# A change to a kernel

A Trainium2 kernel in raw Bass. Each change is traced through the code before it is run; then its result is given, and at the end why.

## The inputs

From the reference program:

~~~python
kernel_name = 'mk_gnn_resnorm_d2_gnn_r8_81a827'
~~~

The reference program's inputs, by name, type and shape:

~~~text
x: float32 [6250, 128]
src: int32 [100000]
dst: int32 [100000]
edge_attr_128: float32 [100000, 128]
edge_type_100: int32 [100000]
L0_gnn_fc_w: float32 [512, 128]
L0_gnn_attn: float32 [100, 4, 128]
L1_gnn_W: float32 [128, 128]
L1_gnn_b: float32 [128]
L1_gnn_a1_w: float32 [128]
L1_gnn_a1_b: float32 [1]
L1_gnn_a2_w: float32 [128]
L1_gnn_a2_b: float32 [1]
~~~

## The kernel

This version passes the check below. Parts that the changes do not touch are left out, as marked.

~~~python
from contextlib import ExitStack
import concourse.bass as bass
from concourse import mybir
ALU = mybir.AluOpType
ACT = mybir.ActivationFunctionType
AX = mybir.AxisListType
F32 = mybir.dt.float32
BF16 = mybir.dt.bfloat16
I32 = mybir.dt.int32
U16 = mybir.dt.uint16
F16 = mybir.dt.float16
P = 128
N = 6250
E = 100000
NP = P * -(-N // P)
BN = 122
BMUL, BSHIFT = 2149, 18
NS = -(-N // BN)
NX = NS * BN
NLAST = N - (NS - 1) * BN
PMAIN = 112
CHUNKS = [(q, min(q + 8, NS)) for q in range(0, NS, 8)]
HC = 4
HCHUNKS = NS // HC
TG = 4
GE = TG * P
G0 = 4 * -(-E // (4 * GE))
EP = G0 * GE
T0 = G0 * TG
HALF = T0 // 2
# ... lines 31 to 33 left out
W = 64
NREL, NH = 100, 4
D4 = NH * P
SLOTS = 4
S1 = 8
LAG = 3
AHEAD = 5
HROW = P + 2
HX = P + 3
OROW = P + 1
BIG = 1.0e30
SLOPE0, SLOPE1, EPS = 0.2, 0.01, 1e-5
J = 32
PARTS3 = 3
RSLOTS = 4
RLAG = 3
CH = -(-T1 // P)
TS = CH * P * P
TRASH = 2 * TS
MAX_PASSES = max(-(-NP // W), GE // J)
PASS_IN = 16 * TG * G0 // SLOTS
PASS_SC = 16 * G0 // SLOTS
def build(nc, x, x_t, e, src_pg, dst_pg, dst_g, rel_g, fcT, attn, WT, Wn, b, a1, a1b, a2, a2b, out):
    with ExitStack() as ctx:
        def sb(name, shape, dt=F32):
            return ctx.enter_context(nc.sbuf_tensor(name, shape, dt))
        def sem(name):
            return ctx.enter_context(nc.semaphore(name))
        def sems(name, n):
            return [sem(f"{name}{i}") for i in range(n)]
        base_dram = nc.dram_tensor("base_dram", (2, G0), I32).ap()
        table = nc.dram_tensor("sorted_edges", (TRASH + NS * J, 1), F32).ap()
        h_dram = nc.dram_tensor("h_rows", (NX, HROW), F32).ap()
        loc_dram = nc.dram_tensor("sorted_sources", (TS // GE, GE), BF16).ap()
# ... lines 68 to 78 left out
        neg_big = sb("neg_big", [P, 1])
# ... lines 80 to 122 left out
        o_all = arena[:, h_end:o_end]
        o_sb = arena[0:BN, h_end:o_end].rearrange("p (b k) -> p b k", b=NS + 1)
        xn = arena[0:BN, o_end:o_end + NS * P].rearrange("p (b k) -> p b k", b=NS)
        accT = sb("accT", [P, max(NP + W, NX)])
# ... lines 127 to 153 left out
        sm = sb("sm", [P, TG, 2])
        top = sb("top", [P, 2])
        top_old = sb("top_old", [P, 2])
        dm = sb("dm", [P, 4])
        decay = sb("decay", [P, 4])
        el = sb("el", [P, 2, TG])
        ed = sb("ed", [P, 2, TG])
        pr = sb("pr", [P, 2, TG])
# ... lines 162 to 167 left out
        w_flat = w_sb[:, :, :, :].rearrange("p a b k -> p (a b k)")
        tab = w_flat[:, 0:2 * CH * P].rearrange("p (s k) -> p s k", s=2)
        tab_sum = e_sb[:, :, :, :].rearrange("p s u k -> p (s u k)")[:, 0:CH * P]
        src_i, dst_i = [w_flat[:, j * T0:(j + 1) * T0].bitcast(I32) for j in range(2)]
        mT = w_flat[:, 0:GE].bitcast(BF16).rearrange("p (s k) -> p s k", s=2)
        pen = w_flat[:, 2 * GE:4 * GE].rearrange("p (s k) -> p s k", s=2)
        row_room = [e_sb[:, :, :, :].rearrange("p s u k -> p (s u k)")[:, j * TG * HROW:(j + 1) * TG * HROW]
                    for j in range(3)] + [msg[:, :, :, :].rearrange("p s u k -> p (s u k)")[:, 0:TG * HROW]]
        hg = [xg[:, k, :, :] for k in range(SLOTS)] + [r.rearrange("p (u k) -> p u k", u=TG) for r in row_room]
# ... lines 177 to 182 left out
        loc_row = z[:, 1, :, :].rearrange("p a k -> p (a k)").bitcast(BF16).rearrange("p (s k) -> p s k", s=RSLOTS)
# ... lines 184 to 186 left out
        spots = [f.rearrange("p (u k) -> p u k", u=TG)
                 for f in (z_flat[:, 0:GE], z_flat[:, GE:2 * GE], w_flat[:, GE:2 * GE], hs_flat[:, GE:2 * GE])]
        junk = hs[:, :, :].rearrange("p a k -> p (a k)")[:, 0:GE]
# ... lines 190 to 192 left out
        both = z_flat[:, 0:CH * P].bitcast(I32)
# ... lines 194 to 198 left out
        before = accT[0:NS, 2 * GE:2 * GE + T0]
# ... lines 200 to 204 left out
        FP = [ctx.enter_context(nc.psum_tensor(f"FP{i}", [P, 2, 512], F32)) for i in range(2)]
        WP = [ctx.enter_context(nc.psum_tensor(f"WP{i}", [P, 512], F32)) for i in range(2)]
        def turned(q):
            return FP[q // HC % 2][0:BN, 0, q % HC * P:(q % HC + 1) * P]
        def h_raw(q):
            bank = (FP[q // HC % 2][0:BN, 1, :], WP[q // HC % 2][0:BN, :])[q % HC // 2]
            return bank[:, q % 2 * HX:(q % 2 + 1) * HX]
        EPS_T = ctx.enter_context(nc.psum_tensor("EP", [P, 512], F32))
        AP_ = ctx.enter_context(nc.psum_tensor("AP", [P, 512], F32))
        s_load = sem("s_load")
        xt_in = sem("xt_in")
        acc_free = sem("acc_free")
        acc_zero = sem("acc_zero")
# ... lines 218 to 304 left out
        max_step = sem("max_step")
# ... lines 306 to 308 left out
        s1_ready = sem("s1_ready")
# ... lines 310 to 315 left out
        pen_ready = sem("pen_ready")
        v_done = sem("v_done")
        m_ready = sem("m_ready")
        decay_ready = sem("decay_ready")
        sm_done = sem("sm_done")
        ed_ready = sem("ed_ready")
        pr_ready = sem("pr_ready")
        sm_read = sem("sm_read")
# ... lines 324 to 326 left out
        st_ready = sem("st_ready")
        s_out = sem("s_out")
        NLOADS = 14
        def pass_count(eng):
            eng.wait_ge(s_passes, 1)
            return eng.value_load(passes[0:1, 0:1], min_val=1, max_val=MAX_PASSES)
        def group_count(eng):
            eng.wait_ge(s_count, 1)
            return eng.value_load(more_groups[0:1, 0:1], min_val=0, max_val=G1 - G1_LEAST)
        def meet(eng, p):
            eng.sem_inc(pass_end, 1)
            eng.wait_ge(pass_go, p + 1)
            eng.sem_inc(meet_turn, 1)
# ... lines 340 to 368 left out
            def group(g, k, lead):
                if not lead:
                    sp.wait_ge(f_done, 2 * (g - SLOTS + 1))
                sp.dma_start(e_sb[:, k % SLOTS, :, :],
                             e[bass.ds(g * P, P), :].rearrange("p (u k) -> p u k", u=TG)).then_inc(e_in[k % SLOTS], 16)
                if k >= 2 or not lead:
                    sp.wait_ge(rel_absd, g - 1)
                sp.dma_start(rel_sb[:, k % 2, :],
                             rel_g[bass.ds(g, 1), :].to_broadcast([NREL, GE])).then_inc(rel_in[k % 2], 16)
# ... lines 378 to 394 left out
            def sources(g, k, lead):
                if not lead:
                    sp.wait_ge(mT_ready, g - RSLOTS + 1)
                sp.dma_start(loc_row[:, k % RSLOTS, :],
                             loc_dram[bass.ds(g, 1), :].to_broadcast([P, GE])).then_inc(loc_in[k % RSLOTS], 16)
# ... lines 400 to 431 left out
            def group(g, k, lead):
                pool.wait_ge(pk_ready, g + 1)
                if not lead:
                    pool.wait_ge(x_added, g - SLOTS + 1)
                pool.sem_inc(pool_turn, 1)
                for u in range(TG):
                    pool.indirect_dma_start(xg[:, k, u, 0:P], None, x[:, :], bass.IndirectOffsetOnAxis(
                        ap=pks[:, k, u:u + 1], axis=0)).then_inc(xg_in[k], 16)
            def scatter(g, k, lead):
                pool.wait_ge(r_copied, 2 * g + 2)
                if k:
                    pool.wait_ge(sc_in[k - 1], PASS_SC * p + 16 + (g - k) * 4)
                elif not lead:
                    pool.wait_ge(sc_in[SLOTS - 1], PASS_SC * p + g * 4)
                pool.sem_inc(pool_turn, 1)
                pool.indirect_dma_start(table[:, :], bass.IndirectOffsetOnAxis(ap=ridx[:, k:k + 1], axis=0),
                                        runs[:, k, :], None).then_inc(sc_in[k], 16)
# ... lines 449 to 469 left out
            def group1(g, k, lead):
                pool.wait_ge(i1_ready, g + 1)
                if not lead:
                    pool.wait_ge(o_done, g - S1 + 1)
                pool.sem_inc(pool_turn, 1)
                for u in range(TG):
                    pool.indirect_dma_start(hg[k][:, u, :], None, h_dram[:, :], bass.IndirectOffsetOnAxis(
                        ap=idx1[:, k, u:u + 1], axis=0)).then_inc(g_in[k], 16)
# ... lines 478 to 491 left out
        def _(act):
            act.wait_ge(s_const, 2)
            act.wait_ge(s_pk, 1)
            def numbers(g, k, lead):
                if not lead:
                    act.wait_ge(xg_in[k], PASS_IN * p + 16 * TG + (g - k - SLOTS) * 16)
                nc.scalar.activation(pks[:, k, :], pk[:, bass.ds(g, 1), :].rearrange("p o k -> p (o k)"),
                                     ACT.Copy).then_inc(pk_ready, 1)
            def relation(g, k, lead):
                act.wait_ge(rel_in[k % 2], 16 + (g - k % 2) * 8)
                if not (lead and k == 0):
                    act.wait_ge(rel_ready, g)
                nc.scalar.activation(rel_abs[:, :], rel_sb[:, k % 2, :], ACT.Abs,
                                     bias=neg_col[0:NREL, :]).then_inc(rel_absd, 1)
                act.wait_ge(rel_absd, g + 1)
                if k >= 2 or not lead:
                    act.wait_ge(w_done, TG * (g - 1))
                nc.scalar.activation(rel_oh[:, k % 2, :], rel_abs[:, :], ACT.Relu, bias=1.0,
                                     scale=-1.0).then_inc(rel_ready, 1)
            def copy(g, k, lead, u):
                act.wait_ge(w_done, TG * g + u + 1)
                if u % 2 == 0 and not (lead and 2 * k + u // 2 < 2):
                    act.wait_ge(z_done, 2 * g + u // 2 - 1)
                nc.scalar.activation(w_sb[:, u // 2, u % 2, :], WP[u % 2][:, :], ACT.Copy).then_inc(w_copied, 1)
            def blocks(g, k, lead):
                if k >= 2 or not lead:
                    act.wait_ge(r_done, g - 1)
                for u in range(TG):
                    ins = nc.scalar.activation(boh[:, k % 2, u, :],
                                               onehot[:, :, bass.ds(g * TG + u, 1)].rearrange("p b o -> p (b o)"),
                                               ACT.Identity, bias=0.0, scale=pay[:, bass.ds(g * TG + u, 1)])
                ins.then_inc(boh_ready, 1)
            def compact(g, k, lead):
                act.wait_ge(r_done, g + 1)
                if not lead:
                    act.wait_ge(sc_in[k], PASS_SC * p + 16 + (g - k - SLOTS) * 4)
                nc.scalar.activation(runs[:, k, :], EPS_T[0:NS, 0:J], ACT.Copy).then_inc(r_copied, 1)
                nc.scalar.activation(ridx[:, k:k + 1], spot_i[:, bass.ds(g, 1)], ACT.Copy).then_inc(r_copied, 1)
            def step(g, k, lead, left=SLOTS):
                blocks(g, k, lead)
                copy(g, k, lead, 0)
                copy(g, k, lead, 1)
                if left > 1:
                    relation(g + 1, (k + 1) % SLOTS, lead and k < SLOTS - 1)
                copy(g, k, lead, 2)
                if left > 2:
                    numbers(g + 2, (k + 2) % SLOTS, lead and k < SLOTS - 2)
                copy(g, k, lead, 3)
                compact(g, k, lead)
# ... lines 541 to 556 left out
            for c in range(HCHUNKS + 1):
                if c:
                    act.wait_ge(m_rs, c)
                    for q in range(HC * (c - 1), HC * c):
                        nc.scalar.activation(xn[:, q, :], turned(q), ACT.Identity, bias=nmr[:, q:q + 1],
                                             scale=rstd[:, q:q + 1]).then_inc(n_x1, 1)
                if c < HCHUNKS:
                    run = slice(HC * c, HC * (c + 1))
                    act.wait_ge(m_var, c + 1)
                    nc.scalar.activation(rstd[:, run], mv[:, run, 1], ACT.Sqrt, bias=eps_col[0:BN, :]).then_inc(m_std, 1)
                if c == HCHUNKS // 2:
                    act.wait_ge(t_turned, 1)
                    nc.scalar.activation(both[:, 0:4 * P], EPS_T[:, :], ACT.Copy)
                    nc.scalar.activation(both[:, 4 * P:CH * P], AP_[:, 0:(CH - 4) * P], ACT.Copy).then_inc(t_cast, 1)
            act.wait_ge(s_dec, 1)
            def idx(g, k, lead):
                if not lead:
                    act.wait_ge(g_in[k], 16 * TG + (g - k - S1) * 8)
                nc.scalar.activation(idx1[:, k, :], sd[:, bass.ds(g * TG, TG)], ACT.Copy).then_inc(i1_ready, 1)
            def block_s1(g, k, lead):
                if not lead:
                    act.wait_ge(sm_done, g - S1 + 1)
                nc.scalar.activation(mparts[:, k, 0, :], s1_parts[:, bass.ds(g, 1), :].rearrange("p o c -> p (o c)"),
                                     ACT.Copy).then_inc(s1_ready, 1)
            def penalty(g, k, lead):
                act.wait_ge(mT_ready, g + 1)
                if k >= 2 or not lead:
                    act.wait_ge(v_done, g - 1)
                nc.scalar.activation(pen[:, k % 2, :], mT[:, k % 2, :], ACT.Identity, bias=neg_big[:, :],
                                     scale=BIG).then_inc(pen_ready, 1)
            def decays(g, k, lead):
                act.wait_ge(m_ready, g + 1)
                if k >= 4 or not lead:
                    act.wait_ge(st_ready, g - 3)
                nc.scalar.activation(decay[:, k % 4:k % 4 + 1], dm[:, k % 4:k % 4 + 1], ACT.Exp).then_inc(decay_ready, 1)
            def probs(g, k, lead):
                act.wait_ge(ed_ready, g + 1)
                if k >= 2 or not lead:
                    act.wait_ge(h_scaled, TG * (g - 1))
                nc.scalar.activation(pr[:, k % 2, :], ed[:, k % 2, :], ACT.Exp).then_inc(pr_ready, 1)
            def scale(g, k, lead):
                act.wait_ge(pr_ready, g + 1)
                for u in range(TG):
                    nc.scalar.activation(hg[k][:, u, 0:P + 1], hg[k][:, u, 0:P + 1], ACT.Identity, bias=0.0,
                                         scale=pr[:, k % 2, u:u + 1]).then_inc(h_scaled, 1)
            def step1(g, k, lead, last=False):
                if not last:
                    penalty(g + 1, (k + 1) % S1, lead and k < S1 - 1)
                if not (lead and k == 0):
                    probs(g - 1, (k - 1) % S1, lead)
                    scale(g - 1, (k - 1) % S1, lead)
                    decays(g - 1, (k - 1) % S1, lead)
            more = group_count(act)
            tail = act.snap(more + (G1_LEAST - S1))
# ... lines 611 to 613 left out
            for k in range(AHEAD):
                block_s1(k, k, True)
            penalty(0, 0, True)
            for k in range(S1):
                idx(k + AHEAD, (k + AHEAD) % S1, k < S1 - AHEAD)
                block_s1(k + AHEAD, (k + AHEAD) % S1, k < S1 - AHEAD)
                step1(k, k, True)
# ... lines 621 to 625 left out
            for k in range(S1):
                if k < S1 - AHEAD:
                    idx(tail + (k + AHEAD), k + AHEAD, False)
                    block_s1(tail + (k + AHEAD), k + AHEAD, False)
                step1(tail + k, k, False, k == S1 - 1)
            probs(tail + (S1 - 1), S1 - 1, False)
            scale(tail + (S1 - 1), S1 - 1, False)
            decays(tail + (S1 - 1), S1 - 1, False)
            for c, (q0, q1) in enumerate(CHUNKS):
                run = slice(q0, q1)
                act.wait_ge(n_var, c + 1)
                nc.scalar.activation(rstd[:, run], mv[:, run, 1], ACT.Sqrt, bias=eps_col[0:BN, :]).then_inc(n_std, 1)
                act.wait_ge(n_rs, c + 1)
                for q in range(q0, q1, 2):
                    nc.scalar.activation(xn[:, q, :], xn[:, q, :], ACT.Identity, bias=nmr[:, q:q + 1],
                                         scale=rstd[:, q:q + 1]).then_inc(fin_act, 1)
        @block.tensor
        def _(pe):
            for q in range(NS):
                pe.wait_ge(s_oh, q + 1)
                for hf in range(2):
                    mm = pe.matmul(WP[hf][0:NS, 0:HALF], sel[:, NS - 1 - q:2 * NS - 1 - q],
                                   onehot[:, q, hf * HALF:(hf + 1) * HALF], start=(q == 0), stop=(q == NS - 1))
            mm.then_inc(s_cnt, 1)
            pe.wait_ge(s_pad, 1)
            pe.matmul(EPS_T[0:NS, 0:1], tri[0:NS, 0:NS], pad_f[:, :], start=True, stop=True).then_inc(s_bb, 1)
            pe.wait_ge(s_long, 1)
            pe.matmul(AP_[:, 0:NS], ones[0:NS, :], long_diag[:, :], start=True, stop=True).then_inc(s_longd, 1)
            pe.wait_ge(s_ge, 1)
            pe.wait_ge(s_passes, 1)
            pe.matmul(AP_[:, 0:G1], ones[0:NS, :], ge[:, :], start=True, stop=True).then_inc(s_bb, 1)
            pe.wait_ge(s_tb, 1)
            for q in range(NS):
                if q >= 2:
                    pe.wait_ge(s_picked, q - 1)
                for hf in range(2):
                    pe.matmul(FP[q % 2][:, hf, 0:HALF], tri_b[:, :], onehot[:, q, hf * HALF:(hf + 1) * HALF],
                              start=True, stop=False)
                    mm = pe.matmul(FP[q % 2][:, hf, 0:HALF], ident_b[:, q:q + 1].to_broadcast([P, P]),
                                   off[:, hf * HALF:(hf + 1) * HALF], start=False, stop=True)
                mm.then_inc(s_rank, 1)
            pe.matmul(WP[0][:, 0:2], w_out[:, :], a_col[:, :], start=True, stop=True).then_inc(s_wa, 1)
            pe.wait_ge(s_wac, 1)
            pe.matmul(WP[1][:, 0:HX], cen[:, :], wt_sb[:, :], start=True, stop=True).then_inc(s_wcen, 1)
            pe.wait_ge(s_wcc, 1)
            pe.wait_ge(s_const, 2)
# ... lines 672 to 689 left out
            def aggregate(g, k, lead):
                pe.wait_ge(x_added, g + 1)
                pe.wait_ge(doh_ready, g + 1)
                if not (lead and k == 0):
                    pe.wait_ge(acc_done, g)
                for u in range(TG):
                    mm = pe.matmul(AP_[:, 0:W], msg[:, k % 2, u, :], doh[:, k % 2, u, :], start=(u == 0),
                                   stop=(u == TG - 1))
                mm.then_inc(agg_done, 1)
            def compact(g, k, lead):
                pe.wait_ge(joh_ready, g + 1)
                pe.wait_ge(boh_ready, g + 1)
                if not (lead and k == 0):
                    pe.wait_ge(r_copied, 2 * g)
                for u in range(TG):
                    mm = pe.matmul(EPS_T[0:NS, 0:J], boh[:, k % 2, u, :], joh[:, k % 2, u, :],
                                   start=(u == 0), stop=(u == TG - 1))
                mm.then_inc(r_done, 1)
            def group(g, k, lead):
                products(g, k, lead, 0)
                products(g, k, lead, 1)
                if not (lead and k < 2):
                    aggregate(g - 2, (k - 2) % SLOTS, lead)
                products(g, k, lead, 2)
                products(g, k, lead, 3)
                compact(g, k, lead)
# ... lines 716 to 726 left out
            for c in range(HCHUNKS):
# ... lines 728 to 730 left out
                for q in blocks:
                    mm = pe.transpose(turned(q), accT[:, q * BN:(q + 1) * BN], ident[:, :])
                mm.then_inc(n_tr, 1)
                if c >= 2:
                    pe.wait_ge(n_hb, HC * (c - 1))
                for q in blocks:
                    mm = pe.matmul(h_raw(q), accT[:, q * BN:(q + 1) * BN], wt_sb[:, :], start=True, stop=True)
                mm.then_inc(n_h, 1)
                if c == HCHUNKS // 2 - 2:
                    pe.wait_ge(t_sum, 1)
                    for u in range(CH):
                        mm = pe.transpose((EPS_T, AP_)[u // 4][:, u % 4 * P:(u % 4 + 1) * P],
                                          tab_sum[:, u * P:(u + 1) * P], ident[:, :])
                    mm.then_inc(t_turned, 1)
            pe.wait_ge(n_hb, NS)
            pe.wait_ge(t_cast, 1)
            pe.transpose(EPS_T[0:NS, 0:BN], h_sb[:, :, HX - 1], ident[0:BN, 0:BN]).then_inc(n_s1t, 1)
            pe.wait_ge(n_s1c, 1)
            pe.matmul(AP_[:, 0:G1], s1t[:, :], bg[:, :], start=True, stop=True).then_inc(n_s1g, 1)
            pe.wait_ge(l1_ready, 1)
            def rows(g, k, lead):
                pe.wait_ge(g_in[k], 16 * TG + (g - k) * 8)
                if k >= 2 or not lead:
                    pe.wait_ge(v_done, g - 1)
                for u in range(TG):
                    mm = pe.matmul(FP[k % 2][:, 0, u * P:(u + 1) * P], hg[k][:, u, P + 1:P + 2].to_broadcast([P, P]),
                                   ident[:, :], start=True, stop=True)
                mm.then_inc(rows_done, 1)
            def back(g, k, lead):
                pe.wait_ge(m_ready, g + 1)
                pe.wait_ge(s1_ready, g + 1)
                if not (lead and k == 0):
                    pe.wait_ge(sm_read, g)
                for u in range(TG):
                    mm = pe.matmul(EPS_T[:, u * 2 * PARTS3:(u + 1) * 2 * PARTS3], mT[:, k % 2, u * P:(u + 1) * P],
                                   mparts[:, k, :, :].rearrange("p c a -> p (c a)"), start=True, stop=True)
                mm.then_inc(sm_done, 1)
            def attend(g, k, lead):
                pe.wait_ge(spots_ready, g + 1)
                pe.wait_ge(h_scaled, TG * (g + 1))
                if not (lead and k == 0):
                    pe.wait_ge(st_ready, g)
                for u in range(TG):
                    mm = pe.matmul(AP_[:, 0:P + 1], spots[k % 4][:, u, :], hg[k][:, u, 0:P + 1],
                                   start=(u == 0), stop=(u == TG - 1))
                mm.then_inc(o_done, 1)
            def step1(g, k, lead, last=False):
                if not (lead and k < 2):
                    attend(g - 2, (k - 2) % S1, lead)
                if not last:
                    rows(g + 1, (k + 1) % S1, lead and k < S1 - 1)
                back(g, k, lead)
            more = group_count(pe)
            tail = pe.snap(more + (G1_LEAST - S1))
            rows(0, 0, True)
            for k in range(S1):
                step1(k, k, True)
            with pe.Fori(S1, pe.snap(more + (G1_LEAST - 2 * S1 + 1)), S1) as i:
                for k in range(S1):
                    step1(i + k, k, False)
            for k in range(S1):
                step1(tail + k, k, False, k == S1 - 1)
            attend(tail + (S1 - 2), S1 - 2, False)
            attend(tail + (S1 - 1), S1 - 1, False)
        @block.vector
        def _(dve):
            v = nc.vector
            steps = [0]
            def link(ins):
                steps[0] += 1
                ins.then_inc(dve_step, 1)
                dve.wait_ge(dve_step, steps[0])
# ... lines 803 to 828 left out
            link(v.tensor_reduce(bas_f[:, 0, :], dst_win[:, :, :], AX.X, ALU.min))
            v.tensor_tensor(bas_f[:, 1, :], bas_f[:, 1, :], bas_f[:, 0, :], ALU.subtract).then_inc(s_basef, 1)
            link(v.tensor_scalar(bk_i[:, :], src_i[:, :], BMUL, None, ALU.mult))
            link(v.tensor_scalar(bk_i[:, :], bk_i[:, :], BSHIFT, None, ALU.arith_shift_right))
# ... lines 833 to 923 left out
            def window(g, k, lead):
                if k >= 2 or not lead:
                    dve.wait_ge(agg_done, g - 1)
                v.tensor_tensor(doh[:, k % 2, :, :],
                                iota_row[:, 0:W].rearrange("p (o w) -> p o w", o=1).to_broadcast([P, TG, W]),
                                dloc[:, bass.ds(g * TG, TG)].rearrange("p (u o) -> p u o", o=1)
                                .to_broadcast([P, TG, W]), ALU.is_equal).then_inc(doh_ready, 1)
            def records(g, k, lead):
                if not (lead and k < 2):
                    dve.wait_ge(r_done, g - 1)
                v.tensor_tensor(joh[:, k % 2, :, :], iota_row[:, 0:J].rearrange("p (o w) -> p o w", o=1)
                                .to_broadcast([P, TG, J]),
                                rank[:, bass.ds(g * TG, TG)].rearrange("p (u o) -> p u o", o=1)
                                .to_broadcast([P, TG, J]), ALU.is_equal).then_inc(joh_ready, 1)
            def accumulate(g, k, lead):
                r = dve.value_load(base_rep[0:1, bass.ds(g, 1)], min_val=0, max_val=NP)
                dve.wait_ge(agg_done, g + 1)
                if not (lead and k == 0):
                    dve.wait_ge(acc_done, g)
                v.tensor_tensor(accT[:, bass.ds(r, W)], accT[:, bass.ds(r, W)], AP_[:, 0:W],
                                ALU.add).then_inc(acc_done, 1)
            def weigh_pair(g, k, lead, h):
                dve.wait_ge(f_done, 2 * g + h + 1)
                dve.wait_ge(w_copied, TG * g + 2 * h + 2)
                if not (lead and k == 0):
                    dve.wait_ge(y_done, g)
                v.tensor_tensor(z[:, h, :, :], FP[h][:, :, :], w_sb[:, h, :, :], ALU.mult).then_inc(z_done, 1)
            def slope(g, k, lead):
                dve.wait_ge(z_done, 2 * g + 2)
                if not (lead and k == 0):
                    dve.wait_ge(hs_done, g)
                v.scalar_tensor_tensor(y[:, :, :, :], z[:, :, :, :], SLOPE0, z[:, :, :, :], ALU.mult,
                                       ALU.max).then_inc(y_done, 1)
            def halve(g, k, lead):
                dve.wait_ge(y_done, g + 1)
                if not (lead and k == 0):
                    dve.wait_ge(msg_ready, g)
                v.tensor_tensor(hs[:, :, :], y_all[:, :, 0:D4 // 2], y_all[:, :, D4 // 2:D4],
                                ALU.add).then_inc(hs_done, 1)
            def finish(g, k, lead):
                dve.wait_ge(hs_done, g + 1)
                if not (lead and k < 2):
                    dve.wait_ge(agg_done, g - 1)
                v.tensor_tensor(msg[:, k % 2, :, :], hs[:, :, 0:P], hs[:, :, P:2 * P],
                                ALU.add).then_inc(msg_ready, 1)
            def add_x(g, k, lead):
                dve.wait_ge(msg_ready, g + 1)
                dve.wait_ge(xg_in[k], PASS_IN * p + 16 * TG + (g - k) * 16)
                dve.sem_inc(dve_turn, 1)
                v.tensor_tensor(msg[:, k % 2, :, :], msg[:, k % 2, :, :], xg[:, k, :, 0:P],
                                ALU.add).then_inc(x_added, 1)
# ... lines 975 to 1015 left out
            def moments(first, end):
                for q in range(first, end):
                    ins = v.bn_stats(stats[:, q, :], xn[:, q, :])
                link(ins)
                for q in range(first, end):
                    ins = v.bn_aggr(mv[:, q, :], stats[:, q, :])
                ins.then_inc(n_var, 1)
            def rates(n, run):
                dve.wait_ge(n_std, n)
                link(v.reciprocal(rstd[:, run], rstd[:, run]))
                v.scalar_tensor_tensor(nmr[:, run], mv[:, run, 0], -1.0, rstd[:, run], ALU.mult,
                                       ALU.mult).then_inc(n_rs, 1)
            for c in range(HCHUNKS + 1):
                new, old = range(HC * c, HC * (c + 1)), range(HC * (c - 1), HC * c)
                run = slice(HC * (c - 1), HC * c)
                if c:
# ... lines 1032 to 1034 left out
                    v.scalar_tensor_tensor(nmr[:, run], mv[:, run, 0], -1.0, rstd[:, run], ALU.mult,
                                           ALU.mult).then_inc(m_rs, 1)
                if c < HCHUNKS:
                    dve.wait_ge(n_tr, c + 1)
# ... lines 1039 to 1067 left out
            dve.wait_ge(n_s1t, 1)
            v.tensor_copy(s1t[:, 0:BN], EPS_T[0:NS, 0:BN]).then_inc(n_s1c, 1)
            dve.wait_ge(n_s1g, 1)
            v.tensor_copy(WP[0][:, 0:P], iota_row[:, :])
# ... lines 1072 to 1079 left out
            dve.wait_ge(l1_ready, 1)
            def members(g, k, lead):
                dve.wait_ge(loc_in[k % RSLOTS], 16 + (g - k % RSLOTS) * (16 // RSLOTS))
                if k >= 2 or not lead:
                    dve.wait_ge(sm_done, g - 1)
                    dve.wait_ge(pen_ready, g - 1)
                v.tensor_tensor(mT[:, k % 2, :], loc_row[:, k % RSLOTS, :], WP[1][:, 0:1].to_broadcast([P, GE]),
                                ALU.is_equal).then_inc(mT_ready, 1)
            def update(g, k, lead):
                r = dve.value_load(blk_i[0:1, bass.ds(g, 1)], min_val=0, max_val=NS * OROW)
                dve.wait_ge(o_done, g + 1)
                dve.wait_ge(decay_ready, g + 1)
                if not (lead and k == 0):
                    dve.wait_ge(st_ready, g)
                now = k % SLOTS
                v.scalar_tensor_tensor(o_all[:, bass.ds(r, OROW)], o_all[:, bass.ds(r, OROW)], decay[:, now:now + 1],
                                       AP_[:, 0:OROW], ALU.mult, ALU.add).then_inc(st_ready, 1)
            back_parts = EPS_T[:, 0:2 * TG * PARTS3].rearrange("p (u c a) -> p u c a", c=2, a=PARTS3)
            def edge_parts(g, k, lead):
                dve.wait_ge(sm_done, g + 1)
                v.tensor_reduce(sm[:, :, :], back_parts, AX.X, ALU.add).then_inc(sm_read, 1)
            def edge_sum(g, k, lead):
                dve.wait_ge(sm_read, g + 1)
                v.tensor_tensor(el[:, 0, :], sm[:, :, 0], hg[k][:, :, P + 1], ALU.add).then_inc(edge_step, 1)
            def edge_lrelu(g, k, lead):
                dve.wait_ge(edge_step, 2 * g + 1)
                v.scalar_tensor_tensor(el[:, 1, :], el[:, 0, :], SLOPE1, el[:, 0, :], ALU.mult,
                                       ALU.max).then_inc(edge_step, 1)
            def edge_shift(g, k, lead):
                dve.wait_ge(edge_step, 2 * g + 2)
                if k >= 2 or not lead:
                    dve.wait_ge(pr_ready, g - 1)
                v.tensor_tensor(ed[:, k % 2, :], el[:, 1, :], sm[:, :, 1], ALU.subtract).then_inc(ed_ready, 1)
            def maximum(g, k, lead):
                dve.wait_ge(pen_ready, g + 1)
                dve.wait_ge(rows_done, g + 1)
                dve.sem_inc(dve_turn, 1)
                v.tensor_tensor_reduce(junk[:, :], pen[:, k % 2, :], FP[k % 2][:, 0, :], 1.0, -BIG, ALU.add, ALU.max,
                                       vmax[:, :]).then_inc(v_done, 1)
            def max_old(g, k, lead):
                if k >= 1 or not lead:
                    dve.wait_ge(max_step, 4 * g)
                    dve.wait_ge(m_ready, g)
                v.tensor_tensor(top_old[:, :], top[:, :], start_b[:, bass.ds(g, 1)].to_broadcast([P, 2]),
                                ALU.min).then_inc(max_step, 1)
            def max_raw(g, k, lead):
                dve.wait_ge(v_done, g + 1)
                dve.wait_ge(max_step, 4 * g + 1)
                v.scalar_tensor_tensor(top[:, 0:1], vmax[:, :], s1g[:, bass.ds(g, 1)], top_old[:, 0:1], ALU.add,
                                       ALU.max).then_inc(max_step, 1)
            def max_lrelu(g, k, lead):
                dve.wait_ge(max_step, 4 * g + 2)
                v.scalar_tensor_tensor(top[:, 1:2], top[:, 0:1], SLOPE1, top[:, 0:1], ALU.mult, ALU.max)
                v.scalar_tensor_tensor(mparts[:, k, 1, 0:1], top[:, 0:1], SLOPE1, top[:, 0:1], ALU.mult,
                                       ALU.max).then_inc(max_step, 1)
            def max_rest(g, k, lead):
                dve.wait_ge(max_step, 4 * g + 3)
                if k >= 4 or not lead:
                    dve.wait_ge(decay_ready, g - 3)
                v.tensor_tensor(rest[:, :], top[:, 1:2], mparts[:, k, 1, 0:1], ALU.subtract)
                v.tensor_tensor(mparts[:, k, 1, 1:2], top[:, 1:2], mparts[:, k, 1, 0:1], ALU.subtract)
                v.tensor_tensor(dm[:, k % 4:k % 4 + 1], top_old[:, 1:2], top[:, 1:2], ALU.subtract).then_inc(max_step, 1)
            def max_out(g, k, lead):
                dve.wait_ge(max_step, 4 * g + 4)
                v.tensor_tensor(mparts[:, k, 1, 2:3], rest[:, :], mparts[:, k, 1, 1:2], ALU.subtract).then_inc(m_ready, 1)
            dve.wait_ge(s_ssf, 1)
            def spread(g, k, lead):
                if k >= 4 or not lead:
                    dve.wait_ge(o_done, g - 3)
                v.tensor_tensor(spots[k % 4], WP[0][:, 0:P].rearrange("p (o w) -> p o w", o=1).to_broadcast([P, TG, P]),
                                ssf[:, bass.ds(g * TG, TG)].rearrange("p (u o) -> p u o", o=1)
                                .to_broadcast([P, TG, P]), ALU.is_equal).then_inc(spots_ready, 1)
            def step1(g, k, lead, last=False):
                prev = None if lead and k == 0 else (g - 1, (k - 1) % S1, lead)
                if not (lead and k < LAG):
                    update(g - LAG, (k - LAG) % S1, lead)
                max_old(g, k, lead)
                maximum(g, k, lead)
                if prev:
                    edge_parts(*prev)
                max_raw(g, k, lead)
                if prev:
                    edge_sum(*prev)
                max_lrelu(g, k, lead)
                if prev:
                    edge_lrelu(*prev)
                max_rest(g, k, lead)
                if prev:
                    edge_shift(*prev)
                max_out(g, k, lead)
                if not last:
                    members(g + 1, (k + 1) % S1, lead and k < S1 - 1)
                spread(g, k, lead)
            dve.wait_ge(o_zero, 1)
            dve.wait_ge(s_blk, 1)
            more = group_count(dve)
            tail = dve.snap(more + (G1_LEAST - S1))
            members(0, 0, True)
            for k in range(S1):
                step1(k, k, True)
            with dve.Fori(S1, dve.snap(more + (G1_LEAST - 2 * S1 + 1)), S1) as i:
                for k in range(S1):
                    step1(i + k, k, False)
            for k in range(S1):
                step1(tail + k, k, False, k == S1 - 1)
            for j in range(LAG, 1, -1):
                update(tail + (S1 - j), S1 - j, False)
            last = (tail + (S1 - 1), S1 - 1, False)
            edge_parts(*last)
            edge_sum(*last)
            edge_lrelu(*last)
            edge_shift(*last)
            update(*last)
            def average(q0, q1):
                run = slice(q0, q1)
                link(v.tensor_scalar(rstd[:, run], o_sb[:, run, P], 1.0e-30, None, ALU.max))
                link(v.reciprocal(rstd[:, run], rstd[:, run]))
                for q in range(q0, q1):
                    ins = v.scalar_tensor_tensor(xn[:, q, :], o_sb[:, q, 0:P], rstd[:, q:q + 1], xn[:, q, :],
                                                 ALU.mult, ALU.add)
                link(ins)
                moments(q0, q1)
            def normalise(c):
                q0, q1 = CHUNKS[c]
                rates(c + 1, slice(q0, q1))
                dve.wait_ge(n_rs, c + 1)
                for q in range(q0 + 1, q1, 2):
                    v.tensor_scalar(xn[:, q, :], xn[:, q, :], rstd[:, q:q + 1], nmr[:, q:q + 1], ALU.mult,
                                    ALU.add).then_inc(fin_dve, 1)
            dve.wait_ge(st_ready, dve.snap(more + G1_LEAST))
            average(*CHUNKS[0])
            for c in range(1, len(CHUNKS)):
# ... lines 1212 to 1214 left out
def kernel(x, src, dst, edge_attr_128, edge_type_100, L0_gnn_fc_w, L0_gnn_attn, L1_gnn_W, L1_gnn_b, L1_gnn_a1_w,
# ... lines 1216 to 1244 left out
    args = [nc.dram_tensor(k, a.shape, mybir.dt.from_np(a.dtype), kind="ExternalInput").ap()
            for k, a in arrays.items()]
    args.append(nc.dram_tensor("out_x2", (N, P), F32, kind="ExternalOutput").ap())
# ... lines 1248 to 1251 left out
~~~

## The check

Each version is built for the chip and then run in the instruction-level simulator with its race detector on. The run must end, and the outputs must be finite and agree with the reference within bounds. A version can fail by a data race, a semaphore race, a deadlock, NaN or inf, wrong values, a read of memory that it has not written, or a refusal by the build. The simulator fills memory that was never written with NaN and refuses most reads of bytes that still belong to an earlier tile. The race detector takes semaphore waits and drains, with what follows from them, as order. Queue order serves between TensorE's matmuls and transposes, except in the row-tile case below; on another engine it does not order a compute instruction's write after an earlier compute instruction's read, whatever the distance. It also counts as data races, when nothing orders them, two engines on one PSUM bank and 32-partition quadrant, reads included; two matmuls from different row tiles of one tiling mode into one bank and quadrant; and two Pool instructions in which different Q7 cores both read or both write the same 16 partitions, the cores being counted from each operand's start partition. A wait on an engine's compute instruction covers its earlier compute instructions. Most reads of SBUF or PSUM bytes last written under another tensor's name are refused, padding included.

## Change 1, to the kernel above

~~~diff
--- before.py
+++ after.py
@@ -36,7 +36,7 @@
 D4 = NH * P
 SLOTS = 4
 S1 = 8
-LAG = 3
+LAG = 5
 AHEAD = 5
 HROW = P + 2
 HX = P + 3
@@ -154,8 +154,8 @@
         sm = sb("sm", [P, TG, 2])
         top = sb("top", [P, 2])
         top_old = sb("top_old", [P, 2])
-        dm = sb("dm", [P, 4])
-        decay = sb("decay", [P, 4])
+        dm = sb("dm", [P, S1])
+        decay = sb("decay", [P, S1])
         el = sb("el", [P, 2, TG])
         ed = sb("ed", [P, 2, TG])
         pr = sb("pr", [P, 2, TG])
@@ -169,8 +169,8 @@
         tab = w_flat[:, 0:2 * CH * P].rearrange("p (s k) -> p s k", s=2)
         tab_sum = e_sb[:, :, :, :].rearrange("p s u k -> p (s u k)")[:, 0:CH * P]
         src_i, dst_i = [w_flat[:, j * T0:(j + 1) * T0].bitcast(I32) for j in range(2)]
-        mT = w_flat[:, 0:GE].bitcast(BF16).rearrange("p (s k) -> p s k", s=2)
-        pen = w_flat[:, 2 * GE:4 * GE].rearrange("p (s k) -> p s k", s=2)
+        mT = accT[:, 0:S1 * GE // 2].bitcast(BF16).rearrange("p (s k) -> p s k", s=S1)
+        pen = accT[:, S1 * GE // 2:S1 * GE // 2 + SLOTS * GE].rearrange("p (s k) -> p s k", s=SLOTS)
         row_room = [e_sb[:, :, :, :].rearrange("p s u k -> p (s u k)")[:, j * TG * HROW:(j + 1) * TG * HROW]
                     for j in range(3)] + [msg[:, :, :, :].rearrange("p s u k -> p (s u k)")[:, 0:TG * HROW]]
         hg = [xg[:, k, :, :] for k in range(SLOTS)] + [r.rearrange("p (u k) -> p u k", u=TG) for r in row_room]
@@ -211,6 +211,11 @@
             return bank[:, q % 2 * HX:(q % 2 + 1) * HX]
         EPS_T = ctx.enter_context(nc.psum_tensor("EP", [P, 512], F32))
         AP_ = ctx.enter_context(nc.psum_tensor("AP", [P, 512], F32))
+        def rows_of(k):
+            return FP[k % 2][:, k // 2 % 2, :]
+        def back_of(k):
+            return EPS_T[:, k % SLOTS * 2 * TG * PARTS3:(k % SLOTS + 1) * 2 * TG * PARTS3]
+        sums_of = [bank[:, at:at + OROW] for bank, at in ((AP_, 0), (EPS_T, P), (AP_, 2 * P), (EPS_T, 3 * P - 1))]
         s_load = sem("s_load")
         xt_in = sem("xt_in")
         acc_free = sem("acc_free")
@@ -580,15 +585,15 @@
                                      ACT.Copy).then_inc(s1_ready, 1)
             def penalty(g, k, lead):
                 act.wait_ge(mT_ready, g + 1)
-                if k >= 2 or not lead:
-                    act.wait_ge(v_done, g - 1)
-                nc.scalar.activation(pen[:, k % 2, :], mT[:, k % 2, :], ACT.Identity, bias=neg_big[:, :],
+                if k >= SLOTS or not lead:
+                    act.wait_ge(v_done, g - 3)
+                nc.scalar.activation(pen[:, k % SLOTS, :], mT[:, k, :], ACT.Identity, bias=neg_big[:, :],
                                      scale=BIG).then_inc(pen_ready, 1)
             def decays(g, k, lead):
                 act.wait_ge(m_ready, g + 1)
-                if k >= 4 or not lead:
-                    act.wait_ge(st_ready, g - 3)
-                nc.scalar.activation(decay[:, k % 4:k % 4 + 1], dm[:, k % 4:k % 4 + 1], ACT.Exp).then_inc(decay_ready, 1)
+                if not lead:
+                    act.wait_ge(st_ready, g - S1 + 2)
+                nc.scalar.activation(decay[:, k:k + 1], dm[:, k:k + 1], ACT.Exp).then_inc(decay_ready, 1)
             def probs(g, k, lead):
                 act.wait_ge(ed_ready, g + 1)
                 if k >= 2 or not lead:
@@ -599,12 +604,13 @@
                 for u in range(TG):
                     nc.scalar.activation(hg[k][:, u, 0:P + 1], hg[k][:, u, 0:P + 1], ACT.Identity, bias=0.0,
                                          scale=pr[:, k % 2, u:u + 1]).then_inc(h_scaled, 1)
-            def step1(g, k, lead, last=False):
-                if not last:
-                    penalty(g + 1, (k + 1) % S1, lead and k < S1 - 1)
+            def step1(g, k, lead, ahead=True):
+                if ahead:
+                    penalty(g + 2, (k + 2) % S1, lead and k < S1 - 2)
+                if not (lead and k < 2):
+                    probs(g - 2, (k - 2) % S1, lead)
+                    scale(g - 2, (k - 2) % S1, lead)
                 if not (lead and k == 0):
-                    probs(g - 1, (k - 1) % S1, lead)
-                    scale(g - 1, (k - 1) % S1, lead)
                     decays(g - 1, (k - 1) % S1, lead)
             more = group_count(act)
             tail = act.snap(more + (G1_LEAST - S1))
@@ -614,6 +620,7 @@
             for k in range(AHEAD):
                 block_s1(k, k, True)
             penalty(0, 0, True)
+            penalty(1, 1, True)
             for k in range(S1):
                 idx(k + AHEAD, (k + AHEAD) % S1, k < S1 - AHEAD)
                 block_s1(k + AHEAD, (k + AHEAD) % S1, k < S1 - AHEAD)
@@ -627,9 +634,10 @@
                 if k < S1 - AHEAD:
                     idx(tail + (k + AHEAD), k + AHEAD, False)
                     block_s1(tail + (k + AHEAD), k + AHEAD, False)
-                step1(tail + k, k, False, k == S1 - 1)
-            probs(tail + (S1 - 1), S1 - 1, False)
-            scale(tail + (S1 - 1), S1 - 1, False)
+                step1(tail + k, k, False, k < S1 - 2)
+            for k in range(S1 - 2, S1):
+                probs(tail + k, k, False)
+                scale(tail + k, k, False)
             decays(tail + (S1 - 1), S1 - 1, False)
             for c, (q0, q1) in enumerate(CHUNKS):
                 run = slice(q0, q1)
@@ -750,48 +758,49 @@
             pe.wait_ge(l1_ready, 1)
             def rows(g, k, lead):
                 pe.wait_ge(g_in[k], 16 * TG + (g - k) * 8)
-                if k >= 2 or not lead:
-                    pe.wait_ge(v_done, g - 1)
+                if k >= SLOTS or not lead:
+                    pe.wait_ge(v_done, g - 3)
                 for u in range(TG):
-                    mm = pe.matmul(FP[k % 2][:, 0, u * P:(u + 1) * P], hg[k][:, u, P + 1:P + 2].to_broadcast([P, P]),
+                    mm = pe.matmul(rows_of(k)[:, u * P:(u + 1) * P], hg[k][:, u, P + 1:P + 2].to_broadcast([P, P]),
                                    ident[:, :], start=True, stop=True)
                 mm.then_inc(rows_done, 1)
             def back(g, k, lead):
                 pe.wait_ge(m_ready, g + 1)
                 pe.wait_ge(s1_ready, g + 1)
-                if not (lead and k == 0):
-                    pe.wait_ge(sm_read, g)
+                if k >= SLOTS or not lead:
+                    pe.wait_ge(sm_read, g - 3)
                 for u in range(TG):
-                    mm = pe.matmul(EPS_T[:, u * 2 * PARTS3:(u + 1) * 2 * PARTS3], mT[:, k % 2, u * P:(u + 1) * P],
+                    mm = pe.matmul(back_of(k)[:, u * 2 * PARTS3:(u + 1) * 2 * PARTS3], mT[:, k, u * P:(u + 1) * P],
                                    mparts[:, k, :, :].rearrange("p c a -> p (c a)"), start=True, stop=True)
                 mm.then_inc(sm_done, 1)
             def attend(g, k, lead):
                 pe.wait_ge(spots_ready, g + 1)
                 pe.wait_ge(h_scaled, TG * (g + 1))
-                if not (lead and k == 0):
-                    pe.wait_ge(st_ready, g)
+                if k >= SLOTS or not lead:
+                    pe.wait_ge(st_ready, g - 3)
                 for u in range(TG):
-                    mm = pe.matmul(AP_[:, 0:P + 1], spots[k % 4][:, u, :], hg[k][:, u, 0:P + 1],
+                    mm = pe.matmul(sums_of[k % SLOTS], spots[k % 4][:, u, :], hg[k][:, u, 0:P + 1],
                                    start=(u == 0), stop=(u == TG - 1))
                 mm.then_inc(o_done, 1)
-            def step1(g, k, lead, last=False):
-                if not (lead and k < 2):
-                    attend(g - 2, (k - 2) % S1, lead)
-                if not last:
-                    rows(g + 1, (k + 1) % S1, lead and k < S1 - 1)
+            def step1(g, k, lead, ahead=True):
+                if not (lead and k < 3):
+                    attend(g - 3, (k - 3) % S1, lead)
+                if ahead:
+                    rows(g + 2, (k + 2) % S1, lead and k < S1 - 2)
                 back(g, k, lead)
             more = group_count(pe)
             tail = pe.snap(more + (G1_LEAST - S1))
             rows(0, 0, True)
+            rows(1, 1, True)
             for k in range(S1):
                 step1(k, k, True)
             with pe.Fori(S1, pe.snap(more + (G1_LEAST - 2 * S1 + 1)), S1) as i:
                 for k in range(S1):
                     step1(i + k, k, False)
             for k in range(S1):
-                step1(tail + k, k, False, k == S1 - 1)
-            attend(tail + (S1 - 2), S1 - 2, False)
-            attend(tail + (S1 - 1), S1 - 1, False)
+                step1(tail + k, k, False, k < S1 - 2)
+            for k in range(S1 - 3, S1):
+                attend(tail + k, k, False)
         @block.vector
         def _(dve):
             v = nc.vector
@@ -1080,10 +1089,10 @@
             dve.wait_ge(l1_ready, 1)
             def members(g, k, lead):
                 dve.wait_ge(loc_in[k % RSLOTS], 16 + (g - k % RSLOTS) * (16 // RSLOTS))
-                if k >= 2 or not lead:
-                    dve.wait_ge(sm_done, g - 1)
-                    dve.wait_ge(pen_ready, g - 1)
-                v.tensor_tensor(mT[:, k % 2, :], loc_row[:, k % RSLOTS, :], WP[1][:, 0:1].to_broadcast([P, GE]),
+                if not lead:
+                    dve.wait_ge(sm_done, g - S1 + 1)
+                    dve.wait_ge(pen_ready, g - S1 + 1)
+                v.tensor_tensor(mT[:, k, :], loc_row[:, k % RSLOTS, :], WP[1][:, 0:1].to_broadcast([P, GE]),
                                 ALU.is_equal).then_inc(mT_ready, 1)
             def update(g, k, lead):
                 r = dve.value_load(blk_i[0:1, bass.ds(g, 1)], min_val=0, max_val=NS * OROW)
@@ -1091,13 +1100,12 @@
                 dve.wait_ge(decay_ready, g + 1)
                 if not (lead and k == 0):
                     dve.wait_ge(st_ready, g)
-                now = k % SLOTS
-                v.scalar_tensor_tensor(o_all[:, bass.ds(r, OROW)], o_all[:, bass.ds(r, OROW)], decay[:, now:now + 1],
-                                       AP_[:, 0:OROW], ALU.mult, ALU.add).then_inc(st_ready, 1)
-            back_parts = EPS_T[:, 0:2 * TG * PARTS3].rearrange("p (u c a) -> p u c a", c=2, a=PARTS3)
+                v.scalar_tensor_tensor(o_all[:, bass.ds(r, OROW)], o_all[:, bass.ds(r, OROW)], decay[:, k:k + 1],
+                                       sums_of[k % SLOTS], ALU.mult, ALU.add).then_inc(st_ready, 1)
             def edge_parts(g, k, lead):
                 dve.wait_ge(sm_done, g + 1)
-                v.tensor_reduce(sm[:, :, :], back_parts, AX.X, ALU.add).then_inc(sm_read, 1)
+                v.tensor_reduce(sm[:, :, :], back_of(k).rearrange("p (u c a) -> p u c a", c=2, a=PARTS3), AX.X,
+                                ALU.add).then_inc(sm_read, 1)
             def edge_sum(g, k, lead):
                 dve.wait_ge(sm_read, g + 1)
                 v.tensor_tensor(el[:, 0, :], sm[:, :, 0], hg[k][:, :, P + 1], ALU.add).then_inc(edge_step, 1)
@@ -1114,7 +1122,7 @@
                 dve.wait_ge(pen_ready, g + 1)
                 dve.wait_ge(rows_done, g + 1)
                 dve.sem_inc(dve_turn, 1)
-                v.tensor_tensor_reduce(junk[:, :], pen[:, k % 2, :], FP[k % 2][:, 0, :], 1.0, -BIG, ALU.add, ALU.max,
+                v.tensor_tensor_reduce(junk[:, :], pen[:, k % SLOTS, :], rows_of(k), 1.0, -BIG, ALU.add, ALU.max,
                                        vmax[:, :]).then_inc(v_done, 1)
             def max_old(g, k, lead):
                 if k >= 1 or not lead:
@@ -1134,11 +1142,11 @@
                                        ALU.max).then_inc(max_step, 1)
             def max_rest(g, k, lead):
                 dve.wait_ge(max_step, 4 * g + 3)
-                if k >= 4 or not lead:
-                    dve.wait_ge(decay_ready, g - 3)
+                if not lead:
+                    dve.wait_ge(decay_ready, g - S1 + 1)
                 v.tensor_tensor(rest[:, :], top[:, 1:2], mparts[:, k, 1, 0:1], ALU.subtract)
                 v.tensor_tensor(mparts[:, k, 1, 1:2], top[:, 1:2], mparts[:, k, 1, 0:1], ALU.subtract)
-                v.tensor_tensor(dm[:, k % 4:k % 4 + 1], top_old[:, 1:2], top[:, 1:2], ALU.subtract).then_inc(max_step, 1)
+                v.tensor_tensor(dm[:, k:k + 1], top_old[:, 1:2], top[:, 1:2], ALU.subtract).then_inc(max_step, 1)
             def max_out(g, k, lead):
                 dve.wait_ge(max_step, 4 * g + 4)
                 v.tensor_tensor(mparts[:, k, 1, 2:3], rest[:, :], mparts[:, k, 1, 1:2], ALU.subtract).then_inc(m_ready, 1)
@@ -1149,8 +1157,8 @@
                 v.tensor_tensor(spots[k % 4], WP[0][:, 0:P].rearrange("p (o w) -> p o w", o=1).to_broadcast([P, TG, P]),
                                 ssf[:, bass.ds(g * TG, TG)].rearrange("p (u o) -> p u o", o=1)
                                 .to_broadcast([P, TG, P]), ALU.is_equal).then_inc(spots_ready, 1)
-            def step1(g, k, lead, last=False):
-                prev = None if lead and k == 0 else (g - 1, (k - 1) % S1, lead)
+            def step1(g, k, lead, ahead=True):
+                prev = None if lead and k < 2 else (g - 2, (k - 2) % S1, lead)
                 if not (lead and k < LAG):
                     update(g - LAG, (k - LAG) % S1, lead)
                 max_old(g, k, lead)
@@ -1167,29 +1175,32 @@
                 if prev:
                     edge_shift(*prev)
                 max_out(g, k, lead)
-                if not last:
-                    members(g + 1, (k + 1) % S1, lead and k < S1 - 1)
-                spread(g, k, lead)
+                if ahead:
+                    members(g + 2, (k + 2) % S1, lead and k < S1 - 2)
+                if prev:
+                    spread(*prev)
             dve.wait_ge(o_zero, 1)
             dve.wait_ge(s_blk, 1)
             more = group_count(dve)
             tail = dve.snap(more + (G1_LEAST - S1))
             members(0, 0, True)
+            members(1, 1, True)
             for k in range(S1):
                 step1(k, k, True)
             with dve.Fori(S1, dve.snap(more + (G1_LEAST - 2 * S1 + 1)), S1) as i:
                 for k in range(S1):
                     step1(i + k, k, False)
             for k in range(S1):
-                step1(tail + k, k, False, k == S1 - 1)
-            for j in range(LAG, 1, -1):
-                update(tail + (S1 - j), S1 - j, False)
-            last = (tail + (S1 - 1), S1 - 1, False)
-            edge_parts(*last)
-            edge_sum(*last)
-            edge_lrelu(*last)
-            edge_shift(*last)
-            update(*last)
+                step1(tail + k, k, False, k < S1 - 2)
+            for k in range(S1 - 2, S1):
+                last = (tail + k, k, False)
+                edge_parts(*last)
+                edge_sum(*last)
+                edge_lrelu(*last)
+                edge_shift(*last)
+                spread(*last)
+            for k in range(S1 - LAG, S1):
+                update(tail + k, k, False)
             def average(q0, q1):
                 run = slice(q0, q1)
                 link(v.tensor_scalar(rstd[:, run], o_sb[:, run, P], 1.0e-30, None, ALU.max))
~~~

### Trace

1. The diff, in its order.
- Constants: `LAG` 3 to 5. `dm` and `decay` grow to S1 = 8 columns.
- `mT` (8 slots) and `pen` (4 slots) move from `w_flat` into `accT`.
- Helpers: `rows_of(k)` over FP's four banks, `back_of(k)` over EPS_T columns 0..95, `sums_of` over AP_ and EPS_T.
- ACT: `penalty` goes two groups ahead, `probs`/`scale` run for g-2, `decays` for g-1 with 8 slots, and the epilogue is redone.
- PE: `rows` goes two ahead (`v_done, g - 3`), `back` waits `sm_read, g - 3`, `attend` runs for g-3 with `st_ready, g - 3`, and the epilogue runs three `attend` calls.
- DVE: `members` goes two ahead, the `edge_*` functions and `spread` run for g-2, `update` for g-5, and the epilogue follows suit.

2. Space and writers of the new views. GE = 512, so `mT` takes columns 0..2047 of accT and `pen` columns 2048..4095. accT is at least NP+W = 6272+64 = 6336 wide, so both fit. Is anything read unwritten? `members` writes `mT[:, k, :]` before `penalty` or `back` reads it (`mT_ready` directly, `m_ready` through `pen_ready`), and `penalty` writes `pen` before `maximum` reads it. The last printed PE reads of accT are the h matmuls, and DVE waits `n_s1t`, a later PE instruction, before `members`. No gap is printed here.

3. `mT` reuse. `members(8)` writes slot 0 after `sm_done >= 1` and `pen_ready >= 1`, which are `back(0)` and `penalty(0)`. `pen` slot 0 is rewritten by `penalty(4)` after `v_done >= 1`, which is `maximum(0)`. Both counts are exact.

4. `dm`/`decay` reuse. `max_rest(8)` waits `decay_ready >= 1`, which is `decays(0)`. `decays(8)` waits `st_ready >= 8 - 8 + 2 = 2`, covering `update(0)` with one to spare. `update(1)` is in DVE step 6, ahead of `max_out(8)`, so the stricter wait cannot block.

5. `rows_of`. k = 0..3 gives FP[0] bank 0, FP[1] bank 0, FP[0] bank 1, FP[1] bank 1: one 2 KiB bank per slot. `rows(4)` reuses the first after `v_done >= 1`, which is `maximum(0)`. While `maximum(g)` reads its bank, `rows` writes at most three groups ahead, in other banks. No conflict here.

6. Deadlock? DVE step g needs `rows(g)` (PE step g-2), `penalty(g)` (ACT step g-2), `back(g-2)` (PE step g-2) and, for `update(g-5)`, `attend(g-5)` (PE step g-2). PE step g needs `spread(g-3)` from DVE step g-1, `scale(g-3)` from ACT step g-1 and `m_ready` from DVE step g. ACT step g needs `members(g+2)` and `edge_shift(g-2)`, both in DVE step g. `spread(g-2)` waits `o_done >= g-5`, `attend(g-6)`, long past. All edges point to earlier work; no cycle. In the epilogue, DVE does `edge_*` and `spread` for slots 6 and 7, then updates 3..7; PE attends 5, 6, 7. `attend(tail+7)` waits `st_ready >= tail+4`, `update(tail+3)`, the first epilogue update, which needs only `attend(tail+3)` from PE step 6. That terminates.

7. EPS_T is `[P, 512]` F32, 2048 bytes per partition: one bank. It now holds the four `back_of` slots (0..95) and two sums (128..256 and 383..511). The columns are disjoint, but the Trainium skill's PSUM page says a different address in the same bank and quadrant still collides, so guarding must be by bank. Question: is each PE write to EPS_T ordered with each DVE read of it?

8. Take `edge_parts(0)`, run in DVE step 2 because `prev` is (g-2, ...). It reads EPS_T columns 0..23 across 128 partitions. Its wait is `dve.wait_ge(sm_done, g + 1)`, so `sm_done >= 1`: only `back(0)`. DVE waits before it in step 2 are `max_old`'s on `max_step` and `m_ready`, then `pen_ready >= 3` and `rows_done >= 3`. `rows(2)` is issued in PE step 0 before `back(0)`. `penalty(2)` is in ACT step 0 and waits for `mT`, with nothing on `back(1)`. So nothing before `edge_parts(0)` waits for `back(1)`.

9. The other direction: `back(1)` writes EPS_T columns 24..47 on all partitions. Its waits are `m_ready >= 2` (`max_out(1)`, DVE step 1), `s1_ready >= 2`, and no `sm_read` since k = 1 < SLOTS. `max_out(1)` is before `members(3)`, `max_old(2)`, `maximum(2)` and `edge_parts(0)` on DVE. So `back(1)` does not wait for `edge_parts(0)` either. PE's write and DVE's read of one bank and all four quadrants have no order in either direction.

10. Does the middle differ? At g = 16, `edge_parts(14)` waits `sm_done >= 15`; `back(15)` waits `m_ready >= 16`, given in DVE step 15, and `sm_read >= 12`, `edge_parts(11)`. Same gap. The old code had `sm_read, g` in `back` and `edge_parts(g-1)` waiting for the newest `back`, so only one of the two could be active in the bank.

11. The sums have the same trouble. `sums_of` slots 0 and 2 share AP_. `update(0)` is in DVE step 5 and waits `o_done >= 1`. `attend(2)` is in PE step 5 and waits `spots_ready >= 3` (`spread(2)`, DVE step 4), `h_scaled >= 12` (ACT step 4) and, as k = 2 < SLOTS, no `st_ready`. PE writes AP_ 256..384 while DVE may read AP_ 0..128: unordered. For odd slots `update(1)` in step 6 reads EPS_T while `back(5)` or `attend(3)` may write it.

12. Accumulation flags: each `attend` group's four matmuls are contiguous on PE, and every `back` matmul is `start=True, stop=True`, so clearing bits in the shared bank breaks no open group. Values would be right if the accesses stayed apart in time.

13. Left-out lines: no consumer of `dve_turn` or `pool_turn` is printed, and neither `back(1)` nor `edge_parts(0)` waits on them on the printed PE and DVE paths.

14. Weighing: no deadlock, space or unwritten read was found. The missing order between `back(g-1)` and `edge_parts(g-2)` on EPS_T's bank is met first, at g = 2, with the AP_ pair at g = 5 next. The detector counts two engines on one bank and quadrant without order as a data race, disjoint columns included. The forecast is a PSUM bank race.

Verdict before the run: it fails with a data race (chance of passing: 4 in 100).

### Result

The version failed with a data race.

~~~text
PsumBankConflict: PSUM bank conflict (core 0): PE WRITE(EP) and the earlier DVE READ(EP) both use PSUM bank 6, partitions 0-31, and nothing orders them: the earlier instruction is DVE instruction #2191 and engine PE is only synchronized with DVE instructions through #2186.
Prior Instruction I-5177 : DVE TensorReduce wait:S[sm_done]>=1 out=[dt.float32@sm_set:[[8, 128], [1, 8]]] in=[dt.float32@EP_set:[[512, 128], [3, 8], [1, 3]]] op=AluOpType.add axis=AxisListType.X  update:S[sm_read]++1
Current Instruction I-3440 :  PE Matmult wait:S[s1_ready]>=2 out=[dt.float32@EP_set+24:[[512, 128], [1, 6]]] in=[dt.bfloat16@mparts_set+6:[[48, 128], [1, 6]], dt.bfloat16@accT_set+512:[[12688, 128], [1, 128]]] start_tensor_calc=True stop_tensor_calc=True tile_size=(128, 128) tile_position=(0, 0) 
~~~

## Trying a fix

Step 9 found it: PE's write `EP_set+24` with `s1_ready`>=2 is `back(1)`, DVE's `sm_done`>=1 read `edge_parts(0)`. Step 11 adds the sums. Each bank must alternate, so sums stay in `AP_`. The epilogue also lacks `ed_ready` before `sm` is rewritten.

~~~diff
--- before.py
+++ after.py
@@ -37,5 +37,5 @@
 SLOTS = 4
 S1 = 8
-LAG = 5
+LAG = 4
 AHEAD = 5
 HROW = P + 2
@@ -216,5 +216,5 @@
         def back_of(k):
             return EPS_T[:, k % SLOTS * 2 * TG * PARTS3:(k % SLOTS + 1) * 2 * TG * PARTS3]
-        sums_of = [bank[:, at:at + OROW] for bank, at in ((AP_, 0), (EPS_T, P), (AP_, 2 * P), (EPS_T, 3 * P - 1))]
+        sums_of = [AP_[:, 0:OROW]] * SLOTS
         s_load = sem("s_load")
         xt_in = sem("xt_in")
@@ -777,6 +777,6 @@
                 pe.wait_ge(spots_ready, g + 1)
                 pe.wait_ge(h_scaled, TG * (g + 1))
-                if k >= SLOTS or not lead:
-                    pe.wait_ge(st_ready, g - 3)
+                if not (lead and k == 0):
+                    pe.wait_ge(st_ready, g)
                 for u in range(TG):
                     mm = pe.matmul(sums_of[k % SLOTS], spots[k % 4][:, u, :], hg[k][:, u, 0:P + 1],
@@ -1165,4 +1165,5 @@
                 maximum(g, k, lead)
                 if prev:
+                    dve.wait_ge(sm_done, g)
                     edge_parts(*prev)
                 max_raw(g, k, lead)
@@ -1195,4 +1196,6 @@
             for k in range(S1 - 2, S1):
                 last = (tail + k, k, False)
+                dve.wait_ge(sm_done, tail + S1)
+                dve.wait_ge(ed_ready, tail + k)
                 edge_parts(*last)
                 edge_sum(*last)
~~~

`edge_parts(g-2)` now follows `back(g-1)`, and `m_ready` puts `back(g)` after it. `attend(g)` follows `update(g-1)`. With `LAG` 5, `attend(tail+4)` would wait on an epilogue update behind `back(tail+7)`, a deadlock; 4 puts `update(tail+3)` in step 7. The `ed_ready` wait covers the epilogue's rewrites of `sm` and `el`. Unprinted uses of `accT`, or of `LAG`, remain the main risk, so passing is likely but not sure. Chance of passing: 80 in 100.

The patched version passed the check.

The run confirms that the patched order satisfies the check; the patched version was not run on a chip. It cures both banks by order, but `sums_of` shrinks to one slot and `edge_parts(g-2)` waits for `back(g-1)`, which gives up overlap. "so sums stay in `AP_`" is no necessity: splitting by parity over `EPS_T` and `AP_`, with further waits, might also serve, but that was not run. The `ed_ready` wait was not tested alone.

## Why change 1 failed

The deciding rule, in the check and on the Trainium skill's PSUM page, is order by bank and 32-partition quadrant, not by column. Before the change, `sm_read, g` and `st_ready, g` made PE and DVE take turns.

A run on a chip could be spoilt: that page measures `PSUM_COLLISION`, status 1004 and wrong data when such accesses overlap. This kernel on a chip is not run.

The trace in hindsight. Steps 7 to 9 decided it.

Step 14 is false in "with the AP_ pair at g = 5 next": `edge_parts(1)` against `back(2)` follows at DVE step 3, and `attend(1)` against `edge_parts(2)`, both on `EPS_T`, at step 4.

Step 6 is false in "needs only `attend(tail+3)`": `update` also waits for `decay_ready` and `st_ready`. No cycle follows.

The trace missed an epilogue race: `edge_parts` of each of the last two groups overwrites `sm` with no wait that covers the previous group's `edge_shift`, which reads it. Step 11's sums and this race are mended in the patched version, but neither was run alone. Step 13 speaks for the printed lines only. The failing run settles only the first pair.

To carry over. When a change packs more slots into one PSUM bank, check by bank and quadrant that each engine's access, read or write, is ordered with every other engine's access to any slot there, not only to its own slot.
